# A change to a kernel

A Trainium2 kernel in Tile for eight cores. Each change is traced through the code before it is run; then its result is given, and at the end why.

## The inputs

From the reference program:

~~~python
kernel_name = 'mk_decoder_preln_d1_seqx_r8_658dee'
~~~

The reference program's inputs, by name, type and shape, before any split over the cores:

~~~text
x: bfloat16 [2, 512, 128]
ctx_768: bfloat16 [2, 32, 96]
L0_attn_W_attn: bfloat16 [128, 384]
L0_attn_b_attn: bfloat16 [384]
L0_attn_W_proj: bfloat16 [128, 128]
L0_attn_b_proj: bfloat16 [128]
L0_xattn_Wq: bfloat16 [128, 1024]
L0_xattn_Wk: bfloat16 [96, 1024]
L0_xattn_Wv: bfloat16 [96, 1024]
L0_xattn_Wo: bfloat16 [1024, 128]
L0_xattn_bo: bfloat16 [128]
L0_ffn_router_w: bfloat16 [8, 128]
L0_ffn_gate_w: bfloat16 [8, 352, 128]
L0_ffn_up_w: bfloat16 [8, 352, 128]
L0_ffn_down_w: bfloat16 [8, 128, 352]
~~~

## The kernel

This version passes the check below.

~~~python
import math
from concourse import mybir
import concourse.bass as bass
F32 = mybir.dt.float32
F32R = mybir.dt.float32r
F16 = mybir.dt.float16
BF = mybir.dt.bfloat16
U32 = mybir.dt.uint32
ACT = mybir.ActivationFunctionType
ALU = mybir.AluOpType
AX = mybir.AxisListType
EPS = 1e-5
RS8 = 8.0 ** -0.5
def input_shard_spec():
    eight = ("core_a", "core_b", "hbm")
    four = ("core_b", "hbm")
    return {
        "x": ("core_a", None, None),
        "ctx_768": ("core_a", None, None),
        "L0_xattn_Wq": (None, four),
        "L0_xattn_Wk": (None, four),
        "L0_xattn_Wv": (None, four),
        "L0_xattn_Wo": (four, None),
        "L0_ffn_gate_w": (eight, None, None),
        "L0_ffn_up_w": (eight, None, None),
        "L0_ffn_down_w": (eight, None, None),
    }
def kernel(tc, ins, outs):
    nc = tc.nc
    E = mybir.EngineType
    with tc.sbuf_pool(name="sb", bufs=1) as sb, tc.psum_pool(name="psM", bufs=3) as psM, \
            tc.psum_pool(name="psW", bufs=1) as psW:
        with tc.manual_schedule(engines={E.PE, E.DVE, E.Activation, E.Pool, E.SP}):
            body(tc, nc, ins, outs[0], sb, psM, psW)
def body(tc, nc, ins, out, sb, psM, psW):
    V, S, G, T = nc.vector, nc.scalar, nc.gpsimd, nc.tensor
    D = nc.sync
    x = ins["x"][0]
    groups = [list(range(8))]
    WT = 1088
    AB = 272
    def t(name, shape, dt):
        return sb.tile(shape, dt, name=name)
    def pm(shape, dt, name):
        return psM.tile(shape, dt, name=name, tag="m")
    wqkv = t("wqkv", [128, 384], BF)
    D.dma_start(out=wqkv[:], in_=ins["L0_attn_W_attn"][:, :])
    S.preload_act_table_set("natural_log_exp_and_others")
    pid_a = S.partition_id()
    pid_v = V.partition_id()
    xo4 = t("xo4", [128, 4, 128], BF)
    D.dma_start(out=xo4[:], in_=x.rearrange("(p j) d -> p j d", j=4))
    xo = t("xo", [128, 1, 128], BF)
    xk = t("xk", [128, 4, 128], BF)
    D.dma_start(out=xk[:, 0:2, :], in_=x[0:256, :].rearrange("(k p) d -> p k d", k=2))
    D.dma_start(out=xk[:, 2:4, :], in_=x[256:512, :].rearrange("(k p) d -> p k d", k=2))
    brow = t("brow", [1, 640], BF)
    D.dma_start(out=brow[:, 0:384], in_=ins["L0_attn_b_attn"][None, :])
    ctx = t("ctx", [32, 96], BF)
    D.dma_start(out=ctx[:], in_=ins["ctx_768"][0])
    rw = t("rw", [8, 128], BF)
    D.dma_start(out=rw[:], in_=ins["L0_ffn_router_w"][:, :])
    cwq = t("cwq", [128, 256], BF)
    D.dma_start(out=cwq[:], in_=ins["L0_xattn_Wq"][:, :])
    cwk = t("cwk", [96, 256], BF)
    D.dma_start(out=cwk[:], in_=ins["L0_xattn_Wk"][:, :])
    cwv = t("cwv", [96, 256], BF)
    D.dma_start(out=cwv[:], in_=ins["L0_xattn_Wv"][:, :])
    cwo = t("cwo", [128, 2, 128], BF)
    D.dma_start(out=cwo[:], in_=ins["L0_xattn_Wo"].rearrange("(c p) f -> p c f", c=2))
    gn = t("gn", [88, 4, 128], BF)
    un = t("un", [88, 4, 128], BF)
    dn = t("dn", [128, 352], BF)
    D.dma_start(out=gn[:], in_=ins["L0_ffn_gate_w"][0].rearrange("(c p) h -> p c h", c=4))
    D.dma_start(out=un[:], in_=ins["L0_ffn_up_w"][0].rearrange("(c p) h -> p c h", c=4))
    D.dma_start(out=dn[:], in_=ins["L0_ffn_down_w"][0])
    wp = t("wp", [128, 128], BF)
    D.dma_start(out=wp[:], in_=ins["L0_attn_W_proj"][:, :])
    D.dma_start(out=brow[:, 384:512], in_=ins["L0_attn_b_proj"][None, :])
    D.dma_start(out=brow[:, 512:640], in_=ins["L0_xattn_bo"][None, :])
    bq, bv, bp, bo = brow[:, 0:128], brow[:, 256:384], brow[:, 384:512], brow[:, 512:640]
    idf = t("idf", [128, 128], F32)
    G.memset(idf[:], 0.0)
    G.affine_select(out=idf[:], in_=idf[:], compare_op=ALU.not_equal, fill=1.0, base=0,
                    pattern=[[-1, 128]], channel_multiplier=1)
    zb = t("zb", [128, 512], BF)
    G.memset(zb[:], 0.0)
    m3 = t("m3", [128, 4, 4], F32)
    G.memset(m3[:], 1.0)
    G.affine_select(out=m3[:], in_=m3[:], compare_op=ALU.is_ge, fill=0.0, base=0,
                    pattern=[[-8, 4], [-32, 4]], channel_multiplier=1)
    G.affine_select(out=m3[:], in_=m3[:], compare_op=ALU.is_ge, fill=0.0, base=7,
                    pattern=[[8, 4], [32, 4]], channel_multiplier=-1)
    mall = t("mall", [128, 4, 32], BF)
    G.memset(mall[:], 1.0)
    G.affine_select(out=mall[:], in_=mall[:], compare_op=ALU.is_ge, fill=0.0, base=0,
                    pattern=[[1, 4], [4, 32]], channel_multiplier=-1)
    iot = t("iot", [128, 8], F32)
    G.iota(iot[:], pattern=[[1, 8]], base=0, channel_multiplier=0, allow_small_or_imprecise_dtypes=True)
    kvd = t("kvd", [128, 4, 64], F16)
    G.memset(kvd[:], 0.0)
    wt = t("wt", [128, WT], BF)
    G.memset(wt[96:128, 960:1088], 0.0)
    pid_g = G.partition_id()
    mj = t("mj", [128, 1, 32], BF)
    G.tensor_copy(mj[:], mall[:, bass.ds(pid_g % 4, 1), :])
    cst = t("cst", [128, 2], F32)
    V.memset(cst[:, 0:1], EPS)
    V.memset(cst[:, 1:2], math.log(RS8))
    eps, lrs = cst[:, 0:1], cst[:, 1:2]
    onesr = t("onesr", [1, 128], BF)
    V.memset(onesr[:], 1.0)
    idb = t("idb", [128, 128], BF)
    idh = t("idh", [128, 128], F16)
    idr = t("idr", [128, 128], F32R)
    cm = t("cm", [128, 128], BF)
    V.tensor_copy(idb[:], idf[:])
    V.tensor_scalar(out=cm[:], in0=idf[:], scalar1=-1.0 / 128, scalar2=None, op0=ALU.add)
    P = [t(f"P{kb}", [128, 16, 128], BF) for kb in range(4)]
    V.memset(P[1][:, :, 0:32], 0.0)
    msk = t("msk", [128, 4], F32)
    V.tensor_reduce(out=msk[:], in_=m3[:], op=ALU.add, axis=AX.X)
    V.tensor_copy(idr[:], idf[:])
    V.tensor_copy(idh[:], idf[:])
    vh = t("vh", [128, 4, 16, 9], F16)
    V.memset(vh[:, :, :, 8:9], 1.0)
    G.memset(P[2][:, :, 0:64], 0.0)
    G.memset(P[3][:, :, 0:96], 0.0)
    wb = psW.tile([128, 512], F32, name="wb", tag="wb")
    def warm(n, w=512):
        for _ in range(n):
            T.matmul(wb[:, 0:w], lhsT=zb[:, 0:128], rhs=zb[:, 0:w], start=True, stop=True)
    st = t("st", [128, 5, 6], F32)
    mv = t("mv", [128, 5, 2], F32)
    lnv = t("lnv", [128, 5], F32)
    rsq = t("rsq", [128, 1], F32)
    rk8 = t("rk8", [128, 4], F32)
    rk = t("rk", [128, 4], F32)
    xT = t("xT", [128, 512], F32R)
    xoT = t("xoT", [128, 128], F32R)
    wc = t("wc", [128, 384], F32R)
    kT = t("kT", [128, 512], F32R)
    qr = t("qr", [128, 128], F32R)
    qz = t("qz", [128, 4, 128], F32R)
    pw0 = pm([128, 256], F32, "pw0")
    pw1 = pm([128, 128], F32, "pw1")
    pxo = pm([128, 128], BF, "pxo")
    with tc.psum_pool(name="psE", bufs=4) as psE:
        def pe(shape, dt, name):
            return psE.tile(shape, dt, name=name, tag="e")
        warm(3)
        T.matmul(pw1[:], lhsT=cm[:], rhs=wqkv[:, 0:128], start=True, stop=True)
        T.matmul(pw0[:], lhsT=cm[:], rhs=wqkv[:, 128:384], start=True, stop=True)
        S.copy(xo[:], xo4[:, bass.ds(pid_a % 4, 1), :])
        V.bn_stats(st[:, 4, :], xo4[:, bass.ds(pid_v % 4, 1), :].rearrange("p a d -> p (a d)"))
        V.tensor_copy(wc[:, 0:128], pw1[:])
        V.bn_aggr(mv[:, 4, :], st[:, 4, :])
        V.tensor_copy(wc[:, 128:256], pw0[:, 0:128])
        pxt = [pe([128, 2, 128], BF, f"pxt{a}") for a in range(2)]
        warm(3, 128)
        T.transpose(pxo[:], xo[:, 0, :], idb[:])
        for a in range(2):
            for b in range(2):
                T.transpose(pxt[a][:, b, :], xk[:, 2 * a + b, :], idb[:])
        S.copy(xoT[:], pxo[:])
        S.activation(out=lnv[:, 4:5], in_=mv[:, 4, 1:2], func=ACT.Ln, bias=eps)
        S.activation(out=rsq[:], in_=lnv[:, 4:5], func=ACT.Exp, scale=-0.5)
        S.copy(xT[:, 0:256], pxt[0][:].rearrange("p a b -> p (a b)"))
        S.copy(xT[:, 256:512], pxt[1][:].rearrange("p a b -> p (a b)"))
        for kb in range(4):
            V.bn_stats(st[:, kb, :], xk[:, kb, :])
        pk = [pe([128, 256], F32, f"pk{a}") for a in range(2)]
        pqr = pm([128, 128], F32, "pqr")
        pq = pe([128, 1, 128], F32, "pq")
        warm(2, 128)
        T.matmul(pqr[:], lhsT=xoT[:], rhs=wc[:, 0:128], start=True, stop=True)
        T.matmul(pq[:, 0, :], lhsT=bq, rhs=onesr[:], start=True, stop=False)
        warm(1, 256)
        T.matmul(pk[0][:], lhsT=wc[:, 128:256], rhs=xT[:, 0:256], start=True, stop=True)
        V.tensor_scalar(out=qr[:], in0=pqr[:], scalar1=rsq[:], scalar2=None, op0=ALU.mult)
        for kb in range(4):
            V.bn_aggr(mv[:, kb, :], st[:, kb, :])
        S.copy(kT[:, 0:256], pk[0][:])
        warm(1, 128)
        T.matmul(pq[:, 0, :], lhsT=qr[:], rhs=idr[:], start=False, stop=True)
        T.matmul(pk[1][:], lhsT=wc[:, 128:256], rhs=xT[:, 256:512], start=True, stop=True)
        warm(2)
        S.activation(out=lnv[:, 0:4], in_=mv[:, 0:4, 1], func=ACT.Ln, bias=eps)
        V.tensor_tensor(out=qz[:], in0=pq[:].to_broadcast([128, 4, 128]),
                        in1=msk[:].rearrange("p (c o) -> p c o", o=1).to_broadcast([128, 4, 128]), op=ALU.mult)
        S.activation(out=rk8[:], in_=lnv[:, 0:4], func=ACT.Exp, scale=-0.5, bias=lrs)
        S.activation(out=rk[:], in_=lnv[:, 0:4], func=ACT.Exp, scale=-0.5)
        V.tensor_copy(kT[:, 256:512], pk[1][:])
        V.tensor_copy(wc[:, 256:384], pw0[:, 128:256])
    ctT = t("ctT", [96, 32], BF)
    cqt = t("cqt", [128, 2, 128], F16)
    rwt = t("rwt", [128, 8], BF)
    rc = t("rc", [128, 8], F32)
    bT = t("bT", [128, 128], F32)
    ab = t("ab", [128, AB], F16)
    bvc = t("bvc", [128, 1], BF)
    boc = t("boc", [128, 1], F32)
    aba = t("aba", [128, 8, AB], F16)
    abo = t("abo", [128, 4, AB], F16)
    wta = t("wta", [128, 8, WT], BF)
    every = t("every", [128, 8, 128], BF)
    def acc(o, lhsT, rhs, start=False):
        T.matmul(o, lhsT=lhsT, rhs=rhs, start=start, stop=False, skip_group_check=True)
    def scores(kb, a):
        nq = 128 - 32 * kb
        ss = psS.tile([128, 2, 512], F32, name=f"ss{kb}{a}", tag="S")
        for r in range(2):
            rr = slice(64 * a + 32 * r, 64 * a + 32 * r + 32)
            T.matmul(ss[:, r, 0:4 * nq], lhsT=kT[rr, 128 * kb:128 * kb + 128], rhs=qz[rr, :, 32 * kb:128],
                     start=True, stop=True)
        S.activation(out=P[kb][:, 8 * a:8 * a + 8, 32 * kb:128].rearrange("p (r c) q -> p r c q", r=2),
                     in_=ss[:, :, 0:4 * nq].rearrange("p r (c q) -> p r c q", c=4), func=ACT.Exp,
                     scale=rk8[:, kb:kb + 1])
    def diag(kb, a, E):
        dg = P[kb][:, 8 * a:8 * a + 8, 32 * kb:32 * kb + 32]
        E.tensor_tensor(out=dg, in0=dg, in1=mj[:].to_broadcast([128, 8, 32]), op=ALU.mult)
    def av(kb, a, first, last):
        for h in range(8 * a, 8 * a + 8):
            T.matmul(pav[:, h, :], lhsT=P[kb][:, h, :], rhs=vh[:, kb, h, :],
                     start=first and h == 0, stop=last, skip_group_check=True)
    seq = [(kb, a) for kb in (1, 0, 2, 3) for a in range(2)]
    with tc.psum_pool(name="psS", bufs=2, reuse_waits="tile") as psS:
        scores(*seq[0])
        diag(*seq[0], G)
        scores(*seq[1])
        diag(*seq[1], G)
        pct = pm([128, 40], BF, "pct")
        T.transpose(pct[0:96, 0:32], ctx[:], idb[0:32, 0:32])
        T.transpose(pct[:, 32:40], rw[:], idb[0:8, 0:8])
        V.tensor_copy(ctT[:], pct[0:96, 0:32])
        V.tensor_copy(rwt[:], pct[:, 32:40])
        pv = pm([128, 4, 16, 8], F32, "pv")
        for kb in range(4):
            T.matmul(pv[:, kb].rearrange("p h d -> p (h d)"), lhsT=xT[:, 128 * kb:128 * kb + 128],
                     rhs=wc[:, 256:384], start=True, stop=True)
        V.tensor_tensor(out=vh[:, :, :, 0:8], in0=pv[:],
                        in1=rk[:].rearrange("p (k a b) -> p k a b", a=1, b=1).to_broadcast([128, 4, 16, 8]),
                        op=ALU.mult)
        pqt = pm([128, 2, 128], F32, "pqt")
        for c in range(2):
            T.matmul(pqt[:, c, :], lhsT=cwq[:, 128 * c:128 * c + 128], rhs=cm[:], start=True, stop=True)
        V.tensor_copy(cqt[:], pqt[:])
        warm(1)
        scores(*seq[2])
        diag(*seq[2], G)
        pkv = pm([128, 4, 32], F32, "pkv")
        for c in range(2):
            T.matmul(pkv[:, c, :], lhsT=cwk[:, 128 * c:128 * c + 128], rhs=ctT[:], start=True, stop=True)
            T.matmul(pkv[:, 2 + c, :], lhsT=cwv[:, 128 * c:128 * c + 128], rhs=ctT[:], start=True, stop=True)
        V.tensor_copy(kvd[0:64, :, 0:32], pkv[0:64, :, :])
        V.tensor_copy(kvd[64:128, :, 32:64], pkv[64:128, :, :])
        pgu = pm([128, 704], BF, "pgu")
        for c in range(4):
            T.transpose(pgu[:, 88 * c:88 * c + 88], gn[:, c, :], idb[0:88, 0:88])
        for c in range(4):
            T.transpose(pgu[:, 352 + 88 * c:440 + 88 * c], un[:, c, :], idb[0:88, 0:88])
        V.tensor_copy(wt[:, 0:704], pgu[:])
        scores(*seq[3])
        diag(*seq[3], G)
        pab = pm([128, 3, 128], F32, "pab")
        for c in range(2):
            T.matmul(pab[:, 2, 64 * c:64 * c + 64], lhsT=cwo[:, c, :], rhs=kvd[:, 2 + c, :], start=True, stop=True)
        for c in range(2):
            T.matmul(pab[:, 0, 64 * c:64 * c + 64], lhsT=cqt[:, c, :], rhs=kvd[:, c, :], start=True, stop=True)
        for c in range(2):
            T.matmul(pab[64 * c:64 * c + 64, 1, :], lhsT=kvd[:, 2 + c, :], rhs=cwo[:, c, :], start=True, stop=True)
        V.tensor_copy(bT[:], pab[:, 2, :])
        V.tensor_scalar(out=ab[:, 0:128], in0=pab[:, 0, :], scalar1=0.125, scalar2=None, op0=ALU.mult)
        V.tensor_copy(ab[:, 128:256], pab[:, 1, :])
        pcol = pm([128, 10], F32, "pcol")
        T.matmul(pcol[:, 0:8], lhsT=cm[:], rhs=rwt[:], start=True, stop=True)
        T.matmul(pcol[:, 8:9], lhsT=bv, rhs=onesr[:, 0:1], start=True, stop=True)
        T.matmul(pcol[:, 9:10], lhsT=bo, rhs=onesr[:, 0:1], start=True, stop=True)
        V.tensor_copy(rc[:], pcol[:, 0:8])
        V.tensor_copy(bvc[:], pcol[:, 8:9])
        V.tensor_copy(boc[:], pcol[:, 9:10])
        bvb = bvc[:].to_broadcast([128, 128])
        pav = pm([128, 16, 9], F32, "pav")
        scores(*seq[4])
        av(*seq[0], True, False)
        warm(1)
        pbr = pm([128, 8], F32, "pbr")
        T.matmul(pbr[:], lhsT=bT[:], rhs=rc[:], start=True, stop=True)
        V.tensor_copy(ab[:, 256:264], pbr[:])
        V.tensor_tensor(out=ab[:, 264:272], in0=pbr[:], in1=ab[:, 256:264], op=ALU.subtract)
        pdn = pm([128, 3, 128], BF, "pdn")
        for c, n in ((0, 128), (1, 128), (2, 96)):
            T.transpose(pdn[0:n, c, :], dn[:, 128 * c:128 * c + n], idb[:])
        V.tensor_copy(wt[:, 704:960], pdn[:, 0:2, :].rearrange("p a b -> p (a b)"))
        V.tensor_copy(wt[0:96, 960:1088], pdn[0:96, 2, :])
        scores(*seq[5])
        av(*seq[1], False, False)
        diag(*seq[4], V)
        diag(*seq[5], V)
        scores(*seq[6])
        av(*seq[2], False, False)
        warm(1)
        scores(*seq[7])
        px = pm([128, 128], F32, "px")
        acc(px[:], onesr[:], bp, True)
        acc(px[:], bvb, wp[:])
        acc(px[:], idb[:], xo[:, 0, :])
        pxT = pm([128, 128], F32, "pxT")
        acc(pxT[:], bp, onesr[:], True)
        acc(pxT[:], wp[:], bvb)
        acc(pxT[:], xo[:, 0, :], idb[:])
        av(*seq[3], False, False)
        av(*seq[4], False, False)
        diag(*seq[6], V)
        diag(*seq[7], V)
        warm(1)
        av(*seq[5], False, False)
        av(*seq[6], False, True)
        av(*seq[7], False, True)
        warm(2)
    with tc.collective(replica_groups=groups, shared_outs=[aba[:], wta[:], every[:]], sems=3) as cc, \
            tc.psum_pool(name="psT", bufs=4, reuse_waits="tile") as psT:
        s0, s1, s2 = cc.sems
        cc.remote_dma_broadcast_einops(aba[:], ab[:], remote_sem=s0, repeat="R p f -> S p R f")
        cc.remote_dma_broadcast_einops(wta[:], wt[:], remote_sem=s1, repeat="R p f -> S p R f")
        cc.wait_inc(s0, 16, acquire=[aba[:]])
        cc.wait_inc(s1, 16, acquire=[wta[:]])
        G.tensor_copy(abo[:], aba[:, bass.ds((pid_g // 4) * 4, 4), :])
        def pT(shape, dt, name):
            return psT.tile(shape, dt, name=name, tag="t")
        rl = t("rl", [128, 16, 1], F32)
        V.reciprocal(rl[:], pav[:, :, 8:9])
        af = t("af", [128, 16, 8], F16)
        V.tensor_tensor(out=af[:], in0=pav[:, :, 0:8], in1=rl[:].to_broadcast([128, 16, 8]), op=ALU.mult)
        pat = pT([128, 128], F16, "pat")
        T.transpose(pat[:], af[:].rearrange("p h d -> p (h d)"), idh[:])
        aT = t("aT", [128, 128], F16)
        V.tensor_copy(aT[:], pat[:])
        acc(px[:], aT[:], wp[:])
        acc(pxT[:], wp[:], aT[:])
        def stats(n):
            s6 = t(f"s6{n}", [128, 6], F32)
            m2 = t(f"m2{n}", [128, 2], F32)
            V.bn_stats(s6[:], px[:])
            V.bn_aggr(m2[:], s6[:])
            return m2
        def rstd(n, m2):
            l = t(f"l{n}", [128, 1], F32)
            r = t(f"r{n}", [128, 1], F32)
            S.activation(out=l[:], in_=m2[:, 1:2], func=ACT.Ln, bias=eps)
            S.activation(out=r[:], in_=l[:], func=ACT.Exp, scale=-0.5)
            return r
        x1t = t("x1t", [128, 128], F16)
        S.copy(x1t[:], pxT[:])
        rs2 = rstd(2, stats(2))
        psc = [pT([128, 256], F32, f"psc{a}") for a in range(2)]
        for a in range(2):
            T.matmul(psc[a][:], lhsT=x1t[:], rhs=abo[:, 2 * a:2 * a + 2, 0:128], start=True, stop=True)
        x1f = t("x1f", [128, 128], F32)
        V.tensor_scalar(out=x1f[:], in0=pxT[:], scalar1=boc[:], scalar2=None, op0=ALU.add)
        plg = pm([128, 8], F32, "plg")
        acc(plg[:], x1f[:], rc[:], True)
        acc(px[:], onesr[:], bo)
        acc(pxT[:], bo, onesr[:])
        warm(3)
        cp = t("cp", [128, 16, 32], F32)
        cs = t("cs", [128, 16, 1], F32)
        cr = t("cr", [128, 16, 1], F32)
        cpn = t("cpn", [128, 16, 32], F16)
        hv = [slice(0, 8), slice(8, 16)]
        for a in range(2):
            S.activation(out=cp[:, hv[a], :], in_=psc[a][:].rearrange("p (h k) -> p h k", k=32), func=ACT.Exp,
                         scale=rs2[:])
        for a in range(2):
            V.tensor_reduce(out=cs[:, hv[a], :], in_=cp[:, hv[a], :], op=ALU.add, axis=AX.X)
        for a in range(2):
            V.reciprocal(cr[:, hv[a], :], cs[:, hv[a], :])
        for a in range(2):
            V.tensor_tensor(out=cpn[:, hv[a], :], in0=cp[:, hv[a], :], in1=cr[:, hv[a], :].to_broadcast([128, 8, 32]),
                            op=ALU.mult)
        pt = t("pt", [128, 4, 128], F16)
        for a in range(2):
            ppt = pT([128, 2, 128], F16, f"ppt{a}")
            for c in range(2):
                T.transpose(ppt[:, c, :], cpn[:, 8 * a + 4 * c:8 * a + 4 * c + 4, :].rearrange("p h k -> p (h k)"),
                            idh[:])
            if a == 0:
                S.copy(pt[:, 0:2, :], ppt[:])
            else:
                V.tensor_copy(pt[:, 2:4, :], ppt[:])
        for cs_ in ((0, 1), (2, 3)):
            for c in cs_:
                acc(plg[:], pt[:, c, :], abo[:, c, 256:264])
                acc(plg[:], pt[:, c, :], abo[:, c, 264:272])
            for c in cs_:
                acc(px[:], pt[:, c, :], abo[:, c, 128:256])
            for c in cs_:
                acc(pxT[:], abo[:, c, 128:256], pt[:, c, :])
        warm(3)
        mx8 = t("mx8", [128, 8], F32)
        ix8 = t("ix8", [128, 8], U32)
        ixf = t("ixf", [128, 1], F32)
        mnr = t("mnr", [128, 1], F16)
        em = t("em", [128, 8], F32)
        emr = t("emr", [128, 8], F16)
        x3 = t("x3", [128, 1, 128], F16)
        V.max(mx8[:], plg[:])
        V.max_index(ix8[:], mx8[:], plg[:])
        m3s = stats(3)
        V.tensor_copy(ixf[:], ix8[:, 0:1])
        V.tensor_scalar(out=mnr[:], in0=m3s[:, 0:1], scalar1=-1.0, scalar2=None, op0=ALU.mult)
        rs3 = rstd(3, m3s)
        acc(pxT[:], mnr[:].to_broadcast([128, 128]), idh[:])
        S.copy(x3[:, 0, :], pxT[:])
        V.tensor_scalar(out=emr[:], in0=iot[:], scalar1=ixf[:], scalar2=rs3[:], op0=ALU.is_equal, op1=ALU.mult)
        V.tensor_scalar(out=em[:], in0=iot[:], scalar1=ixf[:], scalar2=None, op0=ALU.is_equal)
        xe = t("xe", [128, 8, 128], F16)
        for i in range(4):
            pmk = pT([128, 2, 128], F32, f"pmk{i}")
            for e in range(2):
                T.matmul(pmk[:, e, :], lhsT=emr[:, 2 * i + e:2 * i + e + 1].to_broadcast([128, 128]), rhs=idh[:],
                         start=True, stop=True)
            V.tensor_tensor(out=xe[:, 2 * i:2 * i + 2, :], in0=pmk[:], in1=x3[:].to_broadcast([128, 2, 128]),
                            op=ALU.mult)
        S.preload_act_table(ACT.Silu)
        pg = pm([128, 3, 128], F32, "pg")
        pu = [psW.tile([128, 512], F32, name="pu0", tag="wb"), pm([128, 512], F32, "pu1"), pT([128, 512], F32, "pu2")]
        py = [pT([128, n, 128], F32, f"py{i}") for i, n in enumerate((4, 3, 1))]
        hs = t("hs", [128, 3, 128], F32)
        hh = t("hh", [128, 3, 128], BF)
        def up(c):
            for e in range(8):
                T.matmul(pu[c][:, 0:128], lhsT=wta[:, e, 352 + 128 * c:480 + 128 * c], rhs=xe[:, e, :],
                         start=e == 0, stop=e == 7)
        def down(c):
            for i, (e, n) in enumerate(((0, 4), (4, 3), (7, 1))):
                T.matmul(py[i][:], lhsT=hh[:, c, :], rhs=wta[:, e:e + n, 704 + 128 * c:832 + 128 * c],
                         start=c == 0, stop=c == 2)
        for e in range(8):
            for c in range(3):
                T.matmul(pg[:, c, :], lhsT=wta[:, e, 128 * c:128 * c + 128], rhs=xe[:, e, :],
                         start=(e == 0 and c == 0), stop=(e == 7), skip_group_check=True)
        for c in range(3):
            S.activation(out=hs[:, c, :], in_=pg[:, c, :], func=ACT.Silu)
        for c in range(3):
            up(c)
            V.tensor_tensor(out=hh[:, c, :], in0=pu[c][:, 0:128], in1=hs[:, c, :], op=ALU.mult)
            if c:
                down(c - 1)
        down(2)
        ym = t("ym", [128, 8, 128], BF)
        emb = em[:].rearrange("p (e o) -> p e o", o=1)
        V.tensor_tensor(out=ym[:, 0:4, :], in0=py[0][:], in1=emb[:, 0:4, :].to_broadcast([128, 4, 128]), op=ALU.mult)
        for e in (4, 5, 6):
            S.activation(out=ym[:, e, :], in_=py[1][:, e - 4, :], func=ACT.Copy, scale=em[:, e:e + 1])
        V.tensor_scalar(out=ym[:, 7, :], in0=py[2][:, 0, :], scalar1=em[:, 7:8], scalar2=None, op0=ALU.mult)
        for e in (4, 0, 1, 2, 3, 5, 7, 6):
            T.matmul(px[:], lhsT=idb[:], rhs=ym[:, e, :], start=False, stop=e == 6, skip_group_check=True)
        mine = t("mine", [128, 128], BF)
        V.tensor_copy(mine[:], px[:])
        cc.remote_dma_broadcast_einops(every[:], mine[:], remote_sem=s2, repeat="R p f -> S p R f")
        cc.wait_inc(s2, 16, acquire=[every[:]])
    D.dma_start(out=out.rearrange("b (p r) f -> p b (r f)", r=4),
                in_=every[:].rearrange("p (b r) f -> p b (r f)", b=2))
~~~

## The check

Each version is built for the chip and then run in the instruction-level simulator with its race detector on. The run must end, and the outputs must be finite and agree with the reference within bounds. A version can fail by a data race, a semaphore race, a deadlock, NaN or inf, wrong values, a read of memory that it has not written, or a refusal by the build. The simulator fills memory that was never written with NaN and refuses most reads of bytes that still belong to an earlier tile. Tile gives a tile its slot at its first write; tiles of one tag take their slots in the order in which the code first writes them, while other ready work may be reordered; a deadlock over slots is found when the kernel is built. The race detector takes semaphore waits and drains, with what follows from them, as order. Queue order serves between TensorE's matmuls and transposes, except in the row-tile case below; on another engine it does not order a compute instruction's write after an earlier compute instruction's read, whatever the distance. It also counts as data races, when nothing orders them, two engines on one PSUM bank and 32-partition quadrant, reads included; two matmuls from different row tiles of one tiling mode into one bank and quadrant; and two Pool instructions in which different Q7 cores both read or both write the same 16 partitions, the cores being counted from each operand's start partition. A wait on an engine's compute instruction covers its earlier compute instructions. Most reads of SBUF or PSUM bytes last written under another tensor's name are refused, padding included.

## Change 1, to the kernel above

~~~diff
--- before.py
+++ after.py
@@ -6,11 +6,13 @@
 F16 = mybir.dt.float16
 BF = mybir.dt.bfloat16
 U32 = mybir.dt.uint32
+I32 = mybir.dt.int32
 ACT = mybir.ActivationFunctionType
 ALU = mybir.AluOpType
 AX = mybir.AxisListType
 EPS = 1e-5
 RS8 = 8.0 ** -0.5
+SAFE = 75.0
 def input_shard_spec():
     eight = ("core_a", "core_b", "hbm")
     four = ("core_b", "hbm")
@@ -34,6 +36,7 @@
             body(tc, nc, ins, outs[0], sb, psM, psW)
 def body(tc, nc, ins, out, sb, psM, psW):
     V, S, G, T = nc.vector, nc.scalar, nc.gpsimd, nc.tensor
+    E = mybir.EngineType
     D = nc.sync
     x = ins["x"][0]
     groups = [list(range(8))]
@@ -95,6 +98,10 @@
     G.memset(mall[:], 1.0)
     G.affine_select(out=mall[:], in_=mall[:], compare_op=ALU.is_ge, fill=0.0, base=0,
                     pattern=[[1, 4], [4, 32]], channel_multiplier=-1)
+    blk = t("blk", [128, 16], BF)
+    G.tensor_copy(blk[:], m3[:].rearrange("p a b -> p (a b)"))
+    onesc = t("onesc", [128, 1], BF)
+    G.memset(onesc[:], 1.0)
     iot = t("iot", [128, 8], F32)
     G.iota(iot[:], pattern=[[1, 8]], base=0, channel_multiplier=0, allow_small_or_imprecise_dtypes=True)
     kvd = t("kvd", [128, 4, 64], F16)
@@ -127,9 +134,9 @@
     G.memset(P[2][:, :, 0:64], 0.0)
     G.memset(P[3][:, :, 0:96], 0.0)
     wb = psW.tile([128, 512], F32, name="wb", tag="wb")
-    def warm(n, w=512):
+    def warm(n, w=512, o=0):
         for _ in range(n):
-            T.matmul(wb[:, 0:w], lhsT=zb[:, 0:128], rhs=zb[:, 0:w], start=True, stop=True)
+            T.matmul(wb[:, o:o + w], lhsT=zb[:, 0:128], rhs=zb[:, 0:w], start=True, stop=True)
     st = t("st", [128, 5, 6], F32)
     mv = t("mv", [128, 5, 2], F32)
     lnv = t("lnv", [128, 5], F32)
@@ -206,6 +213,13 @@
     every = t("every", [128, 8, 128], BF)
     def acc(o, lhsT, rhs, start=False):
         T.matmul(o, lhsT=lhsT, rhs=rhs, start=start, stop=False, skip_group_check=True)
+    def base(rows, cols):
+        acc(rows[:], onesr[:], bp, True)
+        acc(rows[:], bvc[:].to_broadcast([128, 128]), wp[:])
+        acc(rows[:], idb[:], xo[:, 0, :])
+        acc(cols[:], bp, onesr[:], True)
+        acc(cols[:], wp[:], bvc[:].to_broadcast([128, 128]))
+        acc(cols[:], xo[:, 0, :], idb[:])
     def scores(kb, a):
         nq = 128 - 32 * kb
         ss = psS.tile([128, 2, 512], F32, name=f"ss{kb}{a}", tag="S")
@@ -216,9 +230,9 @@
         S.activation(out=P[kb][:, 8 * a:8 * a + 8, 32 * kb:128].rearrange("p (r c) q -> p r c q", r=2),
                      in_=ss[:, :, 0:4 * nq].rearrange("p r (c q) -> p r c q", c=4), func=ACT.Exp,
                      scale=rk8[:, kb:kb + 1])
-    def diag(kb, a, E):
+    def diag(kb, a, eng):
         dg = P[kb][:, 8 * a:8 * a + 8, 32 * kb:32 * kb + 32]
-        E.tensor_tensor(out=dg, in0=dg, in1=mj[:].to_broadcast([128, 8, 32]), op=ALU.mult)
+        eng.tensor_tensor(out=dg, in0=dg, in1=mj[:].to_broadcast([128, 8, 32]), op=ALU.mult)
     def av(kb, a, first, last):
         for h in range(8 * a, 8 * a + 8):
             T.matmul(pav[:, h, :], lhsT=P[kb][:, h, :], rhs=vh[:, kb, h, :],
@@ -262,6 +276,11 @@
         V.tensor_copy(wt[:, 0:704], pgu[:])
         scores(*seq[3])
         diag(*seq[3], G)
+        k2 = t("k2", [128, 512], BF)
+        q2 = t("q2", [128, 4, 128], BF)
+        kf, qf = kT[:].bitcast(F32), qz[:].bitcast(F32)
+        G.tensor_tensor(out=k2[:], in0=kf, in1=kf, op=ALU.mult)
+        G.tensor_tensor(out=q2[:], in0=qf, in1=qf, op=ALU.mult)
         pab = pm([128, 3, 128], F32, "pab")
         for c in range(2):
             T.matmul(pab[:, 2, 64 * c:64 * c + 64], lhsT=cwo[:, c, :], rhs=kvd[:, 2 + c, :], start=True, stop=True)
@@ -279,7 +298,6 @@
         V.tensor_copy(rc[:], pcol[:, 0:8])
         V.tensor_copy(bvc[:], pcol[:, 8:9])
         V.tensor_copy(boc[:], pcol[:, 9:10])
-        bvb = bvc[:].to_broadcast([128, 128])
         pav = pm([128, 16, 9], F32, "pav")
         scores(*seq[4])
         av(*seq[0], True, False)
@@ -302,13 +320,8 @@
         warm(1)
         scores(*seq[7])
         px = pm([128, 128], F32, "px")
-        acc(px[:], onesr[:], bp, True)
-        acc(px[:], bvb, wp[:])
-        acc(px[:], idb[:], xo[:, 0, :])
         pxT = pm([128, 128], F32, "pxT")
-        acc(pxT[:], bp, onesr[:], True)
-        acc(pxT[:], wp[:], bvb)
-        acc(pxT[:], xo[:, 0, :], idb[:])
+        base(px, pxT)
         av(*seq[3], False, False)
         av(*seq[4], False, False)
         diag(*seq[6], V)
@@ -326,6 +339,8 @@
         cc.wait_inc(s0, 16, acquire=[aba[:]])
         cc.wait_inc(s1, 16, acquire=[wta[:]])
         G.tensor_copy(abo[:], aba[:, bass.ds((pid_g // 4) * 4, 4), :])
+        a2 = t("a2", [128, 4, 128], BF)
+        G.tensor_tensor(out=a2[:], in0=abo[:, :, 0:128], in1=abo[:, :, 0:128], op=ALU.mult)
         def pT(shape, dt, name):
             return psT.tile(shape, dt, name=name, tag="t")
         rl = t("rl", [128, 16, 1], F32)
@@ -338,10 +353,10 @@
         V.tensor_copy(aT[:], pat[:])
         acc(px[:], aT[:], wp[:])
         acc(pxT[:], wp[:], aT[:])
-        def stats(n):
+        def stats(n, src=px):
             s6 = t(f"s6{n}", [128, 6], F32)
             m2 = t(f"m2{n}", [128, 2], F32)
-            V.bn_stats(s6[:], px[:])
+            V.bn_stats(s6[:], src[:])
             V.bn_aggr(m2[:], s6[:])
             return m2
         def rstd(n, m2):
@@ -362,7 +377,13 @@
         acc(plg[:], x1f[:], rc[:], True)
         acc(px[:], onesr[:], bo)
         acc(pxT[:], bo, onesr[:])
-        warm(3)
+        for kb in range(4):
+            T.matmul(wb[:, 16 * kb:16 * kb + 16], lhsT=k2[:, 128 * kb:128 * kb + 128], rhs=blk[:], start=True, stop=True)
+        for c in range(4):
+            T.matmul(wb[:, 64:80], lhsT=q2[:, c, :], rhs=blk[:], start=c == 0, stop=c == 3)
+        for c in range(4):
+            T.matmul(wb[:, 80 + c:81 + c], lhsT=a2[:, c, :], rhs=onesc[:], start=True, stop=True)
+        warm(2, 384, 128)
         cp = t("cp", [128, 16, 32], F32)
         cs = t("cs", [128, 16, 1], F32)
         cr = t("cr", [128, 16, 1], F32)
@@ -396,7 +417,11 @@
                 acc(px[:], pt[:, c, :], abo[:, c, 128:256])
             for c in cs_:
                 acc(pxT[:], abo[:, c, 128:256], pt[:, c, :])
-        warm(3)
+        warm(3, 384, 128)
+        gk = t("gk", [128, 4], F32)
+        gcol = t("gcol", [128, 3], BF)
+        g1 = t("g1", [1, 4], F32)
+        okf = t("okf", [1, 1], I32)
         mx8 = t("mx8", [128, 8], F32)
         ix8 = t("ix8", [128, 8], U32)
         ixf = t("ixf", [128, 1], F32)
@@ -423,6 +448,12 @@
             V.tensor_tensor(out=xe[:, 2 * i:2 * i + 2, :], in0=pmk[:], in1=x3[:].to_broadcast([128, 2, 128]),
                             op=ALU.mult)
         S.preload_act_table(ACT.Silu)
+        V.tensor_reduce(out=gk[:], in_=wb[:, 0:64].rearrange("p (k h) -> p k h", h=16), op=ALU.max, axis=AX.X)
+        V.tensor_reduce(out=gcol[:, 1:2], in_=wb[:, 64:80], op=ALU.max, axis=AX.X)
+        V.tensor_reduce(out=gcol[:, 2:3], in_=wb[:, 80:84], op=ALU.max, axis=AX.X)
+        V.tensor_tensor(out=gk[:], in0=gk[:], in1=rk8[:], op=ALU.mult)
+        V.tensor_tensor(out=gk[:], in0=gk[:], in1=rk8[:], op=ALU.mult)
+        V.tensor_reduce(out=gcol[:, 0:1], in_=gk[:], op=ALU.max, axis=AX.X)
         pg = pm([128, 3, 128], F32, "pg")
         pu = [psW.tile([128, 512], F32, name="pu0", tag="wb"), pm([128, 512], F32, "pu1"), pT([128, 512], F32, "pu2")]
         py = [pT([128, n, 128], F32, f"py{i}") for i, n in enumerate((4, 3, 1))]
@@ -442,6 +473,12 @@
                          start=(e == 0 and c == 0), stop=(e == 7), skip_group_check=True)
         for c in range(3):
             S.activation(out=hs[:, c, :], in_=pg[:, c, :], func=ACT.Silu)
+        for i in range(3):
+            T.matmul(pu[2][0:1, 128 + 128 * i:256 + 128 * i], lhsT=gcol[:, i:i + 1], rhs=idb[:], start=True, stop=True)
+        V.tensor_reduce(out=g1[:, 0:3], in_=pu[2][0:1, 128:512].rearrange("p (a b) -> p a b", b=128), op=ALU.max, axis=AX.X)
+        V.tensor_tensor(out=g1[:, 3:4], in0=g1[:, 0:1], in1=g1[:, 1:2], op=ALU.mult)
+        V.scalar_tensor_tensor(out=g1[:, 3:4], in0=g1[:, 2:3], scalar=128.0, in1=g1[:, 3:4], op0=ALU.mult, op1=ALU.max)
+        V.tensor_scalar(out=okf[:], in0=g1[:, 3:4], scalar1=SAFE * SAFE, scalar2=None, op0=ALU.is_le)
         for c in range(3):
             up(c)
             V.tensor_tensor(out=hh[:, c, :], in0=pu[c][:, 0:128], in1=hs[:, c, :], op=ALU.mult)
@@ -458,6 +495,116 @@
             T.matmul(px[:], lhsT=idb[:], rhs=ym[:, e, :], start=False, stop=e == 6, skip_group_check=True)
         mine = t("mine", [128, 128], BF)
         V.tensor_copy(mine[:], px[:])
+        def exact():
+            S.preload_act_table_set("natural_log_exp_and_others")
+            prk = pT([128, 4, 128], F32, "prk")
+            for kb in range(4):
+                T.matmul(prk[:, kb, :], lhsT=rk8[:, kb:kb + 1].to_broadcast([128, 128]), rhs=idf[:], start=True, stop=True)
+            kn = t("kn", [128, 512], F32R)
+            V.tensor_tensor(out=kn[:], in0=prk[:].rearrange("p a b -> p (a b)"), in1=kf, op=ALU.mult)
+            kio = t("kio", [128, 512], F32)
+            jt = t("jt", [128, 4], F32)
+            jc = t("jc", [128, 1], F32)
+            G.iota(kio[:], pattern=[[1, 512]], base=0, channel_multiplier=-4, allow_small_or_imprecise_dtypes=True)
+            G.iota(jt[:], pattern=[[1, 4]], base=0, channel_multiplier=0, allow_small_or_imprecise_dtypes=True)
+            G.tensor_copy(jc[:], jt[:, bass.ds(pid_g % 4, 1)])
+            V.tensor_scalar(out=kio[:], in0=kio[:], scalar1=jc[:], scalar2=-1e10, op0=ALU.is_gt, op1=ALU.mult)
+            sm = t("sm", [128, 512], F32)
+            mx = t("mx", [128, 16], F32)
+            pe_ = t("pe_", [128, 4, 128], F16)
+            peT = t("peT", [128, 4, 128], F16)
+            pa2 = pm([128, 16, 9], F32, "pa2")
+            for h in range(16):
+                r, c = h // 4, h % 4
+                sx = pT([128, 512], F32, f"sx{h}")
+                T.matmul(sx[:], lhsT=qz[32 * r:32 * r + 32, c, :], rhs=kn[32 * r:32 * r + 32, :], start=True, stop=True)
+                V.tensor_tensor(out=sm[:], in0=sx[:], in1=kio[:], op=ALU.add)
+                V.tensor_reduce(out=mx[:, h:h + 1], in_=sm[:], op=ALU.max, axis=AX.X)
+                V.tensor_scalar(out=mx[:, h:h + 1], in0=mx[:, h:h + 1], scalar1=-1.0, scalar2=None, op0=ALU.mult)
+                S.activation(out=pe_[:].rearrange("p a b -> p (a b)"), in_=sm[:], func=ACT.Exp, bias=mx[:, h:h + 1])
+                pp = pT([128, 4, 128], F16, f"pp{h}")
+                for kb in range(4):
+                    T.transpose(pp[:, kb, :], pe_[:, kb, :], idh[:])
+                V.tensor_copy(peT[:], pp[:])
+                for kb in range(4):
+                    T.matmul(pa2[:, h, :], lhsT=peT[:, kb, :], rhs=vh[:, kb, h, :], start=kb == 0 and h == 0,
+                             stop=kb == 3, skip_group_check=True)
+            V.reciprocal(rl[:], pa2[:, :, 8:9])
+            V.tensor_tensor(out=af[:], in0=pa2[:, :, 0:8], in1=rl[:].to_broadcast([128, 16, 8]), op=ALU.mult)
+            pat2 = pT([128, 128], F16, "pat2")
+            T.transpose(pat2[:], af[:].rearrange("p h d -> p (h d)"), idh[:])
+            V.tensor_copy(aT[:], pat2[:])
+            qx = pm([128, 128], F32, "qx")
+            qxT = pm([128, 128], F32, "qxT")
+            base(qx, qxT)
+            acc(qx[:], aT[:], wp[:])
+            acc(qxT[:], wp[:], aT[:])
+            S.copy(x1t[:], qxT[:])
+            r2 = rstd("r2", stats("r2", qx))
+            sx = pT([128, 512], F32, "sxc")
+            T.matmul(sx[:], lhsT=x1t[:], rhs=abo[:, :, 0:128], start=True, stop=True)
+            V.tensor_scalar(out=sm[:], in0=sx[:], scalar1=r2[:], scalar2=None, op0=ALU.mult)
+            s16 = sm[:].rearrange("p (h k) -> p h k", k=32)
+            m16 = mx[:].rearrange("p (h o) -> p h o", o=1)
+            V.tensor_reduce(out=m16, in_=s16, op=ALU.max, axis=AX.X)
+            V.tensor_tensor(out=s16, in0=s16, in1=m16.to_broadcast([128, 16, 32]), op=ALU.subtract)
+            S.activation(out=cp[:], in_=s16, func=ACT.Exp)
+            V.tensor_reduce(out=cs[:], in_=cp[:], op=ALU.add, axis=AX.X)
+            V.reciprocal(cr[:], cs[:])
+            V.tensor_tensor(out=cpn[:], in0=cp[:], in1=cr[:].to_broadcast([128, 16, 32]), op=ALU.mult)
+            pp = pT([128, 4, 128], F16, "ppc")
+            for c in range(4):
+                T.transpose(pp[:, c, :], cpn[:, 4 * c:4 * c + 4, :].rearrange("p h k -> p (h k)"), idh[:])
+            V.tensor_copy(pt[:], pp[:])
+            V.tensor_scalar(out=x1f[:], in0=qxT[:], scalar1=boc[:], scalar2=None, op0=ALU.add)
+            acc(qx[:], onesr[:], bo)
+            acc(qxT[:], bo, onesr[:])
+            lg2 = pm([128, 8], F32, "lg2")
+            acc(lg2[:], x1f[:], rc[:], True)
+            for c in range(4):
+                acc(lg2[:], pt[:, c, :], abo[:, c, 256:264])
+                acc(lg2[:], pt[:, c, :], abo[:, c, 264:272])
+                acc(qx[:], pt[:, c, :], abo[:, c, 128:256])
+                acc(qxT[:], abo[:, c, 128:256], pt[:, c, :])
+            V.max(mx8[:], lg2[:])
+            V.max_index(ix8[:], mx8[:], lg2[:])
+            V.tensor_copy(ixf[:], ix8[:, 0:1])
+            m3x = stats("r3", qx)
+            r3 = rstd("r3", m3x)
+            V.tensor_scalar(out=mnr[:], in0=m3x[:, 0:1], scalar1=-1.0, scalar2=None, op0=ALU.mult)
+            acc(qxT[:], mnr[:].to_broadcast([128, 128]), idh[:])
+            S.copy(x3[:, 0, :], qxT[:])
+            V.tensor_scalar(out=emr[:], in0=iot[:], scalar1=ixf[:], scalar2=r3[:], op0=ALU.is_equal, op1=ALU.mult)
+            V.tensor_scalar(out=em[:], in0=iot[:], scalar1=ixf[:], scalar2=None, op0=ALU.is_equal)
+            for i in range(2):
+                pk_ = pT([128, 4, 128], F32, f"pk_{i}")
+                for e in range(4):
+                    T.matmul(pk_[:, e, :], lhsT=emr[:, 4 * i + e:4 * i + e + 1].to_broadcast([128, 128]), rhs=idh[:],
+                             start=True, stop=True)
+                V.tensor_tensor(out=xe[:, 4 * i:4 * i + 4, :], in0=pk_[:], in1=x3[:].to_broadcast([128, 4, 128]),
+                                op=ALU.mult)
+            S.preload_act_table(ACT.Silu)
+            for c in range(3):
+                gu = [pT([128, 128], F32, f"gu{c}{k}") for k in range(2)]
+                for k in range(2):
+                    for e in range(8):
+                        o = 352 * k + 128 * c
+                        T.matmul(gu[k][:], lhsT=wta[:, e, o:o + 128], rhs=xe[:, e, :], start=e == 0, stop=e == 7)
+                S.activation(out=hs[:, c, :], in_=gu[0][:], func=ACT.Silu)
+                V.tensor_tensor(out=hh[:, c, :], in0=gu[1][:], in1=hs[:, c, :], op=ALU.mult)
+            for i in range(2):
+                yy = pT([128, 4, 128], F32, f"yy{i}")
+                for c in range(3):
+                    T.matmul(yy[:], lhsT=hh[:, c, :], rhs=wta[:, 4 * i:4 * i + 4, 704 + 128 * c:832 + 128 * c],
+                             start=c == 0, stop=c == 2)
+                V.tensor_tensor(out=ym[:, 4 * i:4 * i + 4, :], in0=yy[:],
+                                in1=emb[:, 4 * i:4 * i + 4, :].to_broadcast([128, 4, 128]), op=ALU.mult)
+            for e in range(8):
+                T.matmul(qx[:], lhsT=idb[:], rhs=ym[:, e, :], start=False, stop=e == 7, skip_group_check=True)
+            V.tensor_copy(mine[:], qx[:])
+        ok = nc.values_load(okf[0:1, 0:1], engines=[E.PE, E.DVE, E.Activation, E.Pool], min_val=0, max_val=1)
+        with tc.If(ok < 1):
+            exact()
         cc.remote_dma_broadcast_einops(every[:], mine[:], remote_sem=s2, repeat="R p f -> S p R f")
         cc.wait_inc(s2, 16, acquire=[every[:]])
     D.dma_start(out=out.rearrange("b (p r) f -> p b (r f)", r=4),
~~~

### Trace

1. Hunks in order.
   - `I32`, `SAFE` and `E` in `body`: names only.
   - `blk`, `onesc`: two small SBUF tiles written by Pool.
   - `warm(n, w, o)`: an output column offset within `wb`.
   - `base(rows, cols)` replaces the six printed `acc` calls; `bvb` goes. In `diag`, `E` becomes `eng`.
   - `k2`, `q2`, `a2`: Pool squares of `kT`, `qz`, `abo`.
   - `stats` gains `src`.
   - Guard matmuls into `wb[:, 0:84]`; the two later warms go to columns 128:512.
   - DVE reductions into `gk`, `gcol`; three matmuls into `pu[2][0:1, 128:512]`; `g1`, `okf`.
   - `exact()` under `tc.If(ok < 1)`, using psT tag "t", psM tag "m" and `mine`, after `values_load` on four engines.

2. Python names. Does `E` clash with `diag`'s parameter? It is renamed, and the calls pass `G` or `V` by position. `kf` is bound in the scores block and used later in `exact`, within the same function. The tile names from `stats("r2")` and `rstd("r2")` are `s6r2`, `m2r2`, `lr2`, `rr2`; the old ones are `s62`, `m22`, `l2`, `r2`. No pair is equal, and `pk_0` differs from `pk0`.

3. `blk`. `m3` is zero unless p-8a-32b lies in 0..7, so its 16 columns flatten to one indicator per head. Pool writes `m3` through `affine_select` and then copies all 128 partitions from start 0, so each Q7 core keeps its own 16 partitions. `onesc` is a memset. Both are written long before PE reads them.

4. `k2`, `q2`. All of `kT` is written before this point, by `S.copy(kT[:, 0:256]...)` and `V.tensor_copy(kT[:, 256:512]...)`; `qz` comes from one DVE op. The bitcast keeps the tensor's name and 4-byte element size. Operands are SBUF, so Pool may read them; the Trainium skill bars Pool only from PSUM. Could Pool waiting here form a cycle? Its inputs come from work earlier than the broadcasts, so no.

5. `a2` reads `abo`, the preceding Pool copy. Partitions match at start 0, so each core reads what it wrote itself. The PE wait on `a2` comes after `psc`, which already waits on `abo`; it adds no cycle with peers, since `ab` and `wt` are sent earlier.

6. `wb` columns. kb=0 writes 0:16, kb=1 16:32, kb=3 48:64. The `q2` group writes 64:80, c=0 starting and c=3 stopping. The `a2` products write 80, 81, 82, 83. Does a later start damage data? The Trainium skill's PSUM page says a starting matmul clears the bits over the bank, not the data. The only multi-step group is `q2`, and its four matmuls are adjacent, so no start intervenes. The later `warm(2, 384, 128)` and `warm(3, 384, 128)` cover 128:512 and leave 0:84 intact. Every column that DVE reads is written.

7. Slot of `wb`. `pu0` shares the tag "wb" with one buffer. Is it first written before the guard reads? `pu[0]` is written by `up(0)`, which comes after `V.tensor_reduce(out=gk[:], in_=wb[:, 0:64]...)` and its two companions. Those wait only on earlier PE work. The release then lets `up(0)` proceed: no cycle.

8. psT slots, four buffers. First writes before: `pat`, `psc0`, `psc1`, `ppt0`, `ppt1`, `pmk0..3`, then `py0..2` in `down(0)` and `pu2` in `up(2)`. Now `pu2` is first written by the `gcol` matmuls, ahead of `py0..2`. That is still four live tiles: `pu2` takes a slot freed by a `pmk`, and the three `py` take the other three as DVE finishes the `xe` products. Those products precede the guard reductions on DVE, so the `gcol` matmul does not hold up anything it depends on.

9. Bank sharing in `pu2`. DVE reads `pu[2][0:1, 128:512]`, then PE writes `pu[2][:, 0:128]` in `up(2)`: different columns, same bank, quadrant 0. Is this ordered? `down(0)` stands before `up(2)` on PE and needs `hh[:, 0, :]`, a DVE op later than the `g1` reduction. A wait on it covers the earlier DVE instructions. Tile also tracks same-bank pairs. Closed by the `if c: down(c - 1)` line. Row 0 is fully written over 128:512 by i=0,1,2 before the reduction.

10. Guard arithmetic. `gk` is k² per token, maximum over heads, times `rk8` twice; its maximum goes to `gcol[:, 0:1]`. The three `gcol` columns are all written before the matmuls, and identity `idb` transposes each onto partition 0. `g1[3]` becomes the larger of q²k² and 128·a², compared with 5625. All are finite; `okf` gets 0 or 1 as int32. Is a bf16 reduction output refused? These are `max` reductions, which select and do not sum; nothing is accumulated at low precision. Whether the builder's check also names max is not shown in the printed lines. The `scalar_tensor_tensor` has two SBUF inputs, both at partition 0.

11. psM at the branch. Before it the three slots hold `px`, `pg` and `pu1`. `px` is last read by `V.tensor_copy(mine[:], px[:])`, `pg` by Silu, `pu1` by `hh`. Inside, `pa2`, `qx`, `qxT` take the three; `lg2` needs a fourth, and takes `pa2`'s, last read by the `af` product earlier. No deadlock. psT inside: `prk`, `sx0`, `pp0`, `sx1`, then `pp1` in `prk`'s slot, already read into `kn`. At h=15 the same alternation holds. The `gu` pairs and `yy` rotate likewise. Banks: 3+1+4=8, unchanged.

12. Row tiles. `sx` with h=0..3 uses rows 0:32, h=4 rows 32:64, h=15 rows 96:128. Do two row tiles meet in one bank? Each reuse of a bank follows a DVE or copy read of the previous tile, which itself waits on PE; the new write waits on that release. Ordered.

13. Values on the exact path, should it run. Queries are tokens 4p+j, j = `pid_g % 4`; keys are in natural order. `kio` holds k-4p, and `is_gt` j gives the causal mask. `prk` spreads `rk8` over columns by key, so `kn` has the key scaling. Head h uses rows 32(h//4) and mask c=h%4, as `scores` does. `pa2` starts only at h=0, kb=0. `x1f` is written before `bo` is added to `qxT`, and the add of `boc` matches the first path. `mnr`, `em`, `emr`, `xe`, `ym` and `mine` are all rewritten. `natural_log_exp_and_others` is loaded before Exp and Ln, and Silu is loaded again before use. F32R pairs with F32R, F32 with F32.

14. The branch itself. `okf` is written by DVE before the load; every engine used in `exact()` (PE, DVE, Activation, Pool) is in the `engines` list, and no `D` call occurs inside. `mine` has a valid value on both paths, and the broadcast that reads it follows the If. No remote write or wait stands inside, so cores may take different sides. How `tc.If` treats SP and `values_load` within a collective is not in the printed lines.

15. Space. New tiles: `k2`, `q2`, `a2`, `pe_`, `peT` at 1 KiB each, `kn`, `kio`, `sm` at 2 KiB each, the rest small: about 11 KiB. The kernel's large tiles, `wta` 17 KiB and `P` 16 KiB, leave the total far under 208 KiB.

16. Weighing. No printed line produces a fault. The riskiest new access is the read of `wb[:, 0:84]` before `pu0` takes the bank, closed by the reductions standing ahead of `up(0)`, with the warms moved to column 128. The remaining doubt lies in builder checks on the branch, the register load and the bf16 max outputs. The forecast is a pass.

Verdict before the run: it passes the check (chance of passing: 70 in 100).

### Result

The version passed the check.

## Why change 1 passed

A near version deadlocked:

~~~text
concourse.bass_interp.DeadlockException: Deadlock detected!
Tile pgd_511 (needed by I-512, InstMatmult from kernel.py::382) is waiting for a slot of tag 'm' of pool 'psM' (bufs=3); all of that tag's slots are held by plg_507, pxT_415, px_414.
If the tiles on a line above must be live at the same time, raise bufs= for their tag or give some of them another tag.
Core 0, ins I-513, InstMatmult from kernel.py::382 deadlocked waiting for instruction I-512, InstMatmult from kernel.py::382 to start in instruction I-513
Core 0, ins I-514, InstMatmult from kernel.py::382 deadlocked waiting for instruction I-512, InstMatmult from kernel.py::382 to start in instruction I-514
[cut]
~~~

From that version to this one (the hunks that bear on the fault; one other is left out):

~~~diff
--- before.py
+++ after.py
@@ -135,7 +135,7 @@
     G.memset(P[3][:, :, 0:96], 0.0)
     wb = psW.tile([128, 512], F32, name="wb", tag="wb")
-    def warm(n, w=512):
+    def warm(n, w=512, o=0):
         for _ in range(n):
-            T.matmul(wb[:, 0:w], lhsT=zb[:, 0:128], rhs=zb[:, 0:w], start=True, stop=True)
+            T.matmul(wb[:, o:o + w], lhsT=zb[:, 0:128], rhs=zb[:, 0:w], start=True, stop=True)
     st = t("st", [128, 5, 6], F32)
     mv = t("mv", [128, 5, 2], F32)
@@ -378,12 +378,11 @@
         acc(px[:], onesr[:], bo)
         acc(pxT[:], bo, onesr[:])
-        pgd = pm([128, 80], F32, "pgd")
         for kb in range(4):
-            T.matmul(pgd[:, 16 * kb:16 * kb + 16], lhsT=k2[:, 128 * kb:128 * kb + 128], rhs=blk[:], start=True, stop=True)
+            T.matmul(wb[:, 16 * kb:16 * kb + 16], lhsT=k2[:, 128 * kb:128 * kb + 128], rhs=blk[:], start=True, stop=True)
         for c in range(4):
-            T.matmul(pgd[:, 64:80], lhsT=q2[:, c, :], rhs=blk[:], start=c == 0, stop=c == 3)
-        pcd = pT([1, 512], F32, "pcd")
-        T.matmul(pcd[:], lhsT=onesc[:], rhs=a2[:], start=True, stop=True)
-        warm(2)
+            T.matmul(wb[:, 64:80], lhsT=q2[:, c, :], rhs=blk[:], start=c == 0, stop=c == 3)
+        for c in range(4):
+            T.matmul(wb[:, 80 + c:81 + c], lhsT=a2[:, c, :], rhs=onesc[:], start=True, stop=True)
+        warm(2, 384, 128)
         cp = t("cp", [128, 16, 32], F32)
         cs = t("cs", [128, 16, 1], F32)
@@ -419,7 +418,7 @@
             for c in cs_:
                 acc(pxT[:], abo[:, c, 128:256], pt[:, c, :])
-        warm(3)
+        warm(3, 384, 128)
         gk = t("gk", [128, 4], F32)
-        gcol = t("gcol", [128, 2], BF)
+        gcol = t("gcol", [128, 3], BF)
         g1 = t("g1", [1, 4], F32)
         okf = t("okf", [1, 1], I32)
@@ -450,7 +449,7 @@
                             op=ALU.mult)
         S.preload_act_table(ACT.Silu)
-        V.tensor_reduce(out=gk[:], in_=pgd[:, 0:64].rearrange("p (k h) -> p k h", h=16), op=ALU.max, axis=AX.X)
-        V.tensor_reduce(out=gcol[:, 1:2], in_=pgd[:, 64:80], op=ALU.max, axis=AX.X)
-        V.tensor_reduce(out=g1[:, 2:3], in_=pcd[:], op=ALU.max, axis=AX.X)
+        V.tensor_reduce(out=gk[:], in_=wb[:, 0:64].rearrange("p (k h) -> p k h", h=16), op=ALU.max, axis=AX.X)
+        V.tensor_reduce(out=gcol[:, 1:2], in_=wb[:, 64:80], op=ALU.max, axis=AX.X)
+        V.tensor_reduce(out=gcol[:, 2:3], in_=wb[:, 80:84], op=ALU.max, axis=AX.X)
         V.tensor_tensor(out=gk[:], in0=gk[:], in1=rk8[:], op=ALU.mult)
         V.tensor_tensor(out=gk[:], in0=gk[:], in1=rk8[:], op=ALU.mult)
~~~

The guard matmuls sit where psM's three slots hold `px`, `pxT` and `plg`. All three are still needed: the later `acc(plg[:], pt[:, c, :], ...)`, `acc(px[:], ...)` and `acc(pxT[:], ...)` come behind the guard on TensorE, and `V.max(mx8[:], plg[:])` and `S.copy(x3[:, 0, :], pxT[:])` read after those. A fourth "m" tile first written there waits for a release that lies behind it.

The near version did that with `pgd = pm([128, 80], F32, "pgd")`. Its message names `pgd_511`, `bufs=3` and the holders `plg_507, pxT_415, px_414`; I-513 and I-514 wait for I-512 to start. Tile found this while building, so no program reached a chip.

The passing version writes `wb[:, 16 * kb:16 * kb + 16]`, `wb[:, 64:80]` and `wb[:, 80 + c:81 + c]`. `wb` already holds psW's one slot, so no slot is requested. The cost is keeping columns 0:84 until DVE reads them: `warm(2, 384, 128)` and `warm(3, 384, 128)` write only 128:512, and the three reductions of `wb` precede the products that wait on `up(0)`, where `pu0` takes the slot. A warm's `start=True` clears bits over the bank, not data, by the PSUM page. The deciding rule, a slot at first write, comes from the check's statement and the message; the in-order issue on TensorE comes from the kernel's `tc.manual_schedule`, whose engines include `E.PE`.

The trace in hindsight. Steps 6 and 7 decided it: they closed the column overlap in `wb` and the hand-over of its slot to `pu0`. The trace counted psM slots only at the branch, in step 11, and did not state that all three are held where the guard matmuls stand; the printed version asks for none there. Recounted: 16 columns for each of four `kb`, 16 for `q2` and 4 for `a2` make 84; banks 3+1+4 make 8; the added large tiles make 11 KiB. Steps 10 and 14 left the bf16 max outputs and the branch to lines not printed; the pass settles that the build accepts them. Whether any core took the `exact()` arm is not shown, so its values count as not run.

To carry over. When a matmul group is added between the first and last writes of open accumulations, count the pool slots held at that exact point in TensorE's order, and check that a new tile's slot does not wait on work queued behind it. If a live tile is reused instead, check every later write to its columns up to the last read.
